# Reordered vector adds in the attention turn, filler matmuls on the tensor engine in both feed-forward phases, and a reordered slot in the last phase

A Trainium2 kernel in raw Bass, reviewed for correctness before it was run.

## The reference

~~~python
import numpy as np
import jax
import jax.numpy as jnp
def _softmax(x, axis=-1):
    return jax.nn.softmax(x, axis=axis)
def _gelu(x):
    return jax.nn.gelu(x, approximate=True)
def _silu(x):
    return jax.nn.silu(x)
def _sigmoid(x):
    return jax.nn.sigmoid(x)
def _layernorm(x, axis=-1, eps=1e-05):
    m = jnp.mean(x, axis=axis, keepdims=True)
    v = jnp.var(x, axis=axis, keepdims=True)
    return (x - m) / jnp.sqrt(v + eps)
def _scatter_add(tgt, idx, src, axis=0):
    return tgt.at[idx].add(src)
def _segment_sum(src, seg, n):
    return jax.ops.segment_sum(src, seg, n)
kernel_name = 'mk_seq_postln_d2_jaxref_r8_462d90'
def setup_inputs(seed: int=0):
    np.random.seed(seed)
    _w = jnp.asarray
    def _L0_attn_setup():
        import math
        import jax, jax.numpy as jnp
        import numpy as np
        HEADS = 16
        DIM_HEAD = 64
        NUM_NULL_KV = 2
        ATTN_SCALE = 8.0
        LN_EPS = 1e-05
        def _alibi_slopes(heads):
            start = 2.0 ** (-2.0 ** (-(math.log2(heads) - 3.0)))
            return np.array([start * start ** i for i in range(heads)], dtype=np.float32)
        def _l2norm(t):
            return t / jnp.maximum(jnp.linalg.norm(t, axis=-1, keepdims=True), 1e-12)
        key = jax.random.key(seed)
        ks = jax.random.split(key, 5)
        b, n, dim = (4, 256, 128)
        return {'x': jax.random.normal(ks[0], (b, n, dim), dtype=jnp.float32), 'gamma': jnp.ones((dim,), dtype=jnp.float32), 'w_q': jax.random.normal(ks[1], (dim, HEADS * DIM_HEAD), dtype=jnp.float32) * 0.02, 'w_kv': jax.random.normal(ks[2], (dim, 2 * HEADS * DIM_HEAD), dtype=jnp.float32) * 0.02, 'null_kv': jax.random.normal(ks[3], (HEADS, 2 * NUM_NULL_KV, DIM_HEAD), dtype=jnp.float32), 'q_scale': jnp.ones((DIM_HEAD,), dtype=jnp.float32), 'k_scale': jnp.ones((DIM_HEAD,), dtype=jnp.float32), 'w_out': jax.random.normal(ks[4], (HEADS * DIM_HEAD, dim), dtype=jnp.float32) * 0.02}
    _L0_attn_in = _L0_attn_setup()
    def _L0_ffn_setup():
        import jax, jax.numpy as jnp
        import numpy as np
        S, B, H, I, E = (64, 2, 128, 352, 8)
        key = jax.random.key(seed)
        ks = jax.random.split(key, 5)
        return {'hidden_states': jax.random.normal(ks[0], (S, B, H), dtype=jnp.float32), 'router_w': jax.random.normal(ks[1], (E, H), dtype=jnp.float32) * 0.02, 'gate_w': jax.random.normal(ks[2], (E, I, H), dtype=jnp.float32) * 0.02, 'up_w': jax.random.normal(ks[3], (E, I, H), dtype=jnp.float32) * 0.02, 'down_w': jax.random.normal(ks[4], (E, H, I), dtype=jnp.float32) * 0.02}
    _L0_ffn_in = _L0_ffn_setup()
    def _L1_attn_setup():
        import jax, jax.numpy as jnp
        import numpy as np
        import math
        EMBED_DIM = 128
        NUM_HEADS = 16
        HEAD_DIM = EMBED_DIM // NUM_HEADS
        T, N = (128, 8)
        key = jax.random.key(seed)
        k1, k2, k3, k4 = jax.random.split(key, 4)
        scale = 0.02
        x = jax.random.normal(k1, (T, N, EMBED_DIM), dtype=jnp.float32)
        q_weight = jax.random.normal(k2, (EMBED_DIM, NUM_HEADS, HEAD_DIM), dtype=jnp.float32) * scale
        v_weight = jax.random.normal(k3, (EMBED_DIM, NUM_HEADS, HEAD_DIM), dtype=jnp.float32) * scale
        out_w = jax.random.normal(k4, (EMBED_DIM, EMBED_DIM), dtype=jnp.float32) * scale
        out_b = jnp.zeros((EMBED_DIM,), dtype=jnp.float32)
        return {'x': x, 'q_weight': q_weight, 'v_weight': v_weight, 'out_w': out_w, 'out_b': out_b}
    _L1_attn_in = _L1_attn_setup()
    def _L1_ffn_setup():
        import jax, jax.numpy as jnp
        import numpy as np
        B, S, D = (2, 256, 128)
        I = 64
        E = 16
        TOP_K = 2
        def _mlp(x, wg, wu, wd):
            return jnp.einsum('bsi,id->bsd', jax.nn.silu(x @ wg) * (x @ wu), wd)
        key = jax.random.key(seed)
        ks = jax.random.split(key, 10)
        sc_d = 1.0 / np.sqrt(D)
        sc_i = 1.0 / np.sqrt(I)
        return {'x': jax.random.normal(ks[0], (B, S, D), dtype=jnp.float32), 'gate_w': jax.random.normal(ks[1], (D, E), dtype=jnp.float32) * sc_d, 'gate_b': jnp.zeros((E,), dtype=jnp.float32), 'shared_wg': jax.random.normal(ks[2], (D, I), dtype=jnp.float32) * sc_d, 'shared_wu': jax.random.normal(ks[3], (D, I), dtype=jnp.float32) * sc_d, 'shared_wd': jax.random.normal(ks[4], (I, D), dtype=jnp.float32) * sc_i, 'experts_wg': jax.random.normal(ks[5], (E, D, I), dtype=jnp.float32) * sc_d, 'experts_wu': jax.random.normal(ks[6], (E, D, I), dtype=jnp.float32) * sc_d, 'experts_wd': jax.random.normal(ks[7], (E, I, D), dtype=jnp.float32) * sc_i}
    _L1_ffn_in = _L1_ffn_setup()
    _d = {'L0_attn_x': _L0_attn_in['x'], 'L0_attn_gamma': _L0_attn_in['gamma'], 'L0_attn_w_q': _L0_attn_in['w_q'], 'L0_attn_w_kv': _L0_attn_in['w_kv'], 'L0_attn_null_kv': _L0_attn_in['null_kv'], 'L0_attn_q_scale': _L0_attn_in['q_scale'], 'L0_attn_k_scale': _L0_attn_in['k_scale'], 'L0_attn_w_out': _L0_attn_in['w_out'], 'L0_ffn_router_w': _L0_ffn_in['router_w'], 'L0_ffn_gate_w': _L0_ffn_in['gate_w'], 'L0_ffn_up_w': _L0_ffn_in['up_w'], 'L0_ffn_down_w': _L0_ffn_in['down_w'], 'L1_attn_q_weight': _L1_attn_in['q_weight'], 'L1_attn_v_weight': _L1_attn_in['v_weight'], 'L1_attn_out_w': _L1_attn_in['out_w'], 'L1_attn_out_b': _L1_attn_in['out_b'], 'L1_ffn_gate_w': _L1_ffn_in['gate_w'], 'L1_ffn_gate_b': _L1_ffn_in['gate_b'], 'L1_ffn_shared_wg': _L1_ffn_in['shared_wg'], 'L1_ffn_shared_wu': _L1_ffn_in['shared_wu'], 'L1_ffn_shared_wd': _L1_ffn_in['shared_wd'], 'L1_ffn_experts_wg': _L1_ffn_in['experts_wg'], 'L1_ffn_experts_wu': _L1_ffn_in['experts_wu'], 'L1_ffn_experts_wd': _L1_ffn_in['experts_wd']}
    _x0 = _d['L0_attn_x']
    _d['L0_attn_x'] = jax.random.normal(jax.random.fold_in(jax.random.key(seed), 1), (4, 1024, 128), dtype=_x0.dtype)
    del _x0
    return _d
def reference(L0_attn_x, L0_attn_gamma, L0_attn_w_q, L0_attn_w_kv, L0_attn_null_kv, L0_attn_q_scale, L0_attn_k_scale, L0_attn_w_out, L0_ffn_router_w, L0_ffn_gate_w, L0_ffn_up_w, L0_ffn_down_w, L1_attn_q_weight, L1_attn_v_weight, L1_attn_out_w, L1_attn_out_b, L1_ffn_gate_w, L1_ffn_gate_b, L1_ffn_shared_wg, L1_ffn_shared_wu, L1_ffn_shared_wd, L1_ffn_experts_wg, L1_ffn_experts_wu, L1_ffn_experts_wd):
    def _L0_attn_ref(x, gamma, w_q, w_kv, null_kv, q_scale, k_scale, w_out):
        import math
        import jax, jax.numpy as jnp
        import numpy as np
        HEADS = 16
        DIM_HEAD = 64
        NUM_NULL_KV = 2
        ATTN_SCALE = 8.0
        LN_EPS = 1e-05
        def _alibi_slopes(heads):
            start = 2.0 ** (-2.0 ** (-(math.log2(heads) - 3.0)))
            return np.array([start * start ** i for i in range(heads)], dtype=np.float32)
        def _l2norm(t):
            return t / jnp.maximum(jnp.linalg.norm(t, axis=-1, keepdims=True), 1e-12)
        b, n, dim = x.shape
        mu = jnp.mean(x, axis=-1, keepdims=True)
        var = jnp.mean(jnp.square(x - mu), axis=-1, keepdims=True)
        xn = (x - mu) * jax.lax.rsqrt(var + LN_EPS) * gamma
        q = (xn @ w_q).reshape(b, n, HEADS, DIM_HEAD).transpose(0, 2, 1, 3)
        kv = xn @ w_kv
        k, v = jnp.split(kv, 2, axis=-1)
        k = k.reshape(b, n, HEADS, DIM_HEAD).transpose(0, 2, 1, 3)
        v = v.reshape(b, n, HEADS, DIM_HEAD).transpose(0, 2, 1, 3)
        nkv = null_kv.reshape(HEADS, NUM_NULL_KV, 2, DIM_HEAD)
        nk = jnp.broadcast_to(nkv[:, :, 0][None], (b, HEADS, NUM_NULL_KV, DIM_HEAD))
        nv = jnp.broadcast_to(nkv[:, :, 1][None], (b, HEADS, NUM_NULL_KV, DIM_HEAD))
        k = jnp.concatenate([nk, k], axis=2)
        v = jnp.concatenate([nv, v], axis=2)
        q = _l2norm(q) * q_scale
        k = _l2norm(k) * k_scale
        sim = jnp.einsum('bhid,bhjd->bhij', q, k) * ATTN_SCALE
        j = n + NUM_NULL_KV
        rows = jnp.arange(n)
        cols = jnp.arange(j)
        dist = -jnp.abs(cols[None, :] - (rows[:, None] + NUM_NULL_KV)).astype(sim.dtype)
        slopes = jnp.asarray(_alibi_slopes(HEADS))
        sim = sim + dist[None, None] * slopes[None, :, None, None]
        causal_mask = cols[None, :] > rows[:, None] + NUM_NULL_KV
        neg = -jnp.finfo(sim.dtype).max
        sim = jnp.where(causal_mask[None, None], neg, sim)
        attn = jax.nn.softmax(sim, axis=-1)
        out = jnp.einsum('bhij,bhjd->bhid', attn, v)
        out = out.transpose(0, 2, 1, 3).reshape(b, n, HEADS * DIM_HEAD)
        return out @ w_out
    def _L0_ffn_ref(hidden_states, router_w, gate_w, up_w, down_w):
        import jax, jax.numpy as jnp
        import numpy as np
        S, B, H, I, E = (64, 2, 128, 352, 8)
        router_logits = jnp.einsum('sbh,eh->sbe', hidden_states, router_w)
        routing_indices = jnp.argmax(router_logits, axis=-1)
        out = jnp.zeros_like(hidden_states)
        for e in range(E):
            mask = (routing_indices == e)[..., None]
            xe = jnp.where(mask, hidden_states, 0.0)
            g = jnp.einsum('sbh,ih->sbi', xe, gate_w[e])
            u = jnp.einsum('sbh,ih->sbi', xe, up_w[e])
            ye = jnp.einsum('sbi,hi->sbh', jax.nn.silu(g) * u, down_w[e])
            out = out + jnp.where(mask, ye, 0.0)
        return out
    def _L1_attn_ref(x, q_weight, v_weight, out_w, out_b):
        import jax, jax.numpy as jnp
        import numpy as np
        import math
        EMBED_DIM = 128
        NUM_HEADS = 16
        HEAD_DIM = EMBED_DIM // NUM_HEADS
        T, N = (128, 8)
        head_dim = q_weight.shape[-1]
        inv_sqrt_d = 1.0 / math.sqrt(head_dim)
        q = jnp.einsum('tbm,mhd->tbhd', x, q_weight)
        k = q
        q_sq = jnp.einsum('tbhd,tbhd->tbh', q, q)
        k_sq = jnp.einsum('sbhd,sbhd->sbh', k, k)
        qk = jnp.einsum('tbhd,sbhd->tsbh', q, k)
        squared_dist = q_sq[:, None] + k_sq[None, :] - 2.0 * qk
        attn_logits = -squared_dist * inv_sqrt_d
        attn_weights = jax.nn.softmax(attn_logits, axis=1)
        A = jnp.einsum('mhd,nhd->hmn', q_weight, q_weight) * inv_sqrt_d
        XA = jnp.einsum('tbm,hmn->tbhn', x, A)
        PXA = jnp.einsum('tsbh,sbhm->tbhm', attn_weights, XA)
        Tn, Bn = (x.shape[0], x.shape[1])
        PXAV = jnp.einsum('tbhm,mhd->tbhd', PXA, v_weight).reshape(Tn, Bn, -1)
        return PXAV @ out_w.T + out_b
    def _L1_ffn_ref(x, gate_w, gate_b, shared_wg, shared_wu, shared_wd, experts_wg, experts_wu, experts_wd):
        import jax, jax.numpy as jnp
        import numpy as np
        B, S, D = (2, 256, 128)
        I = 64
        E = 16
        TOP_K = 2
        def _mlp(x, wg, wu, wd):
            return jnp.einsum('bsi,id->bsd', jax.nn.silu(x @ wg) * (x @ wu), wd)
        router_logits = jax.nn.sigmoid(x @ gate_w + gate_b)
        expert_values, expert_indices = jax.lax.top_k(router_logits, k=TOP_K)
        expert_values = expert_values / jnp.sum(expert_values, axis=-1, keepdims=True)
        hg = jnp.einsum('bsd,edi->bsei', x, experts_wg)
        hu = jnp.einsum('bsd,edi->bsei', x, experts_wu)
        all_outputs = jnp.einsum('bsei,eid->bsed', jax.nn.silu(hg) * hu, experts_wd)
        selected = jnp.take_along_axis(all_outputs, expert_indices[..., None], axis=2)
        expert_weighted = jnp.sum(expert_values[..., None] * selected, axis=2)
        return x + _mlp(x, shared_wg, shared_wu, shared_wd) + expert_weighted
    x = L0_attn_x
    x = _layernorm(x + _L0_attn_ref(x, L0_attn_gamma, L0_attn_w_q, L0_attn_w_kv, L0_attn_null_kv, L0_attn_q_scale, L0_attn_k_scale, L0_attn_w_out), axis=-1)
    x = _layernorm(x + _L0_ffn_ref(x, L0_ffn_router_w, L0_ffn_gate_w, L0_ffn_up_w, L0_ffn_down_w), axis=-1)
    x = _layernorm(x + _L1_attn_ref(x, L1_attn_q_weight, L1_attn_v_weight, L1_attn_out_w, L1_attn_out_b), axis=-1)
    x = _layernorm(x + _L1_ffn_ref(x, L1_ffn_gate_w, L1_ffn_gate_b, L1_ffn_shared_wg, L1_ffn_shared_wu, L1_ffn_shared_wd, L1_ffn_experts_wg, L1_ffn_experts_wu, L1_ffn_experts_wd), axis=-1)
    return x
_drawn_inputs = setup_inputs
def setup_inputs(seed=0):
    import zlib
    import numpy as np
    out = dict(_drawn_inputs(seed))
    spreads = {'L0_attn_gamma': (1.0, 0.2),
     'L0_attn_q_scale': (1.0, 0.6),
     'L0_attn_k_scale': (1.0, 0.6),
     'L1_attn_out_b': (0.0, 0.1),
     'L1_ffn_gate_b': (0.0, 0.1)}
    factors = {'L1_attn_q_weight': 8.0, 'L1_attn_v_weight': 8.0, 'L1_attn_out_w': 8.0}
    for name, (base, spread) in spreads.items():
        noise = np.random.default_rng([zlib.crc32(name.encode()), seed]).standard_normal(out[name].shape)
        drawn = base * np.exp(spread * noise) if base else spread * noise
        out[name] = jnp.asarray(drawn.astype(out[name].dtype))
    for name, factor in factors.items():
        out[name] = (out[name] * factor).astype(out[name].dtype)
    return out
~~~

## The kernel before

This version passed the check below.

Parts that the change does not touch are left out, as marked.

~~~python
from contextlib import ExitStack
import numpy as np
import concourse.bass as bass
from concourse import mybir
F32 = mybir.dt.float32
BF16 = mybir.dt.bfloat16
I32 = mybir.dt.int32
U32 = mybir.dt.uint32
ALU = mybir.AluOpType
ACT = mybir.ActivationFunctionType
AX = mybir.AxisListType
P = 128
NB, SEQ, D = 4, 1024, 128
TT = SEQ // P
H, DH = 16, 64
NNULL = 2
HG = 4
NG = H // HG
TURNS = NB * NG
KW = HG * DH
NKEY = SEQ + NNULL
NKT = (NKEY + P - 1) // P
Q0 = [max(0, P * j - NNULL) for j in range(NKT)]
NQ = [SEQ - q for q in Q0]
GROUP = 17
RANKS = DH - 3
ATT_SCALE = 8.0
CEN = SEQ // 2
LIFT = 40.0
EPS = 1e-5
CREDIT = 1
# ... lines 32 to 34 left out
CH = NB * P
# ... lines 36 to 39 left out
ZR = 19
GAP = TURNS * ZR * P - E0 * NB * SEQ
PAIRS = [(t, s) for t in range(NB) for s in range(t + 1, NB)]
# ... lines 43 to 50 left out
FLAT = tuple(g for g in range(NG) if width(HG * g) >= 2 * P)
BLOCKS = [[SEQ // width(HG * g + h) if g in FLAT else 1 for h in range(HG)] for g in range(NG)]
KEYS = NKT * max(sum(n) for n in BLOCKS)
TAB = KEYS + TT * HG
def constants():
# ... lines 56 to 90 left out
    rank = np.concatenate([np.tile(E0 - np.arange(E0), NB), np.tile(E1 - np.arange(E1), NB)])
# ... lines 92 to 100 left out
def build(nc, a, out):
    ctx = ExitStack()
    with ctx:
        def sb(name, shape, dt=F32, scope=ctx):
            return scope.enter_context(nc.sbuf_tensor(name, shape, dt))
        def ps(name, shape, dt=F32, scope=ctx):
            return scope.enter_context(nc.psum_tensor(name, shape, dt))
        X = sb("X", [P, TT, NB, D])
        idf = sb("idf", [P, P])
        idb = sb("idb", [P, P], BF16)
        rank = sb("rank", [P, NB * (E0 + E1)])
# ... lines 112 to 117 left out
        st_zy = ctx.enter_context(nc.semaphore("st_zy"))
        st_z, zero_ok = ctx.enter_context(nc.semaphore("st_z")), ctx.enter_context(nc.semaphore("zero_ok"))
        def chunk(t, c):
            return t[:, bass.ds(c, 1), :, :].rearrange("p a b d -> p (a b) d")
        class Norm:
            def __init__(self, name, slots=1, since=0):
                s = lambda n: ctx.enter_context(nc.semaphore(f"{name}_{n}"))
# ... lines 125 to 176 left out
        NBLK = 40
        FULL = NB * SEQ
        xg = nc.dram_tensor("xg", (E0 * FULL + GAP, D), F32).ap()
        yg = nc.dram_tensor("yg", (E0 * FULL + GAP, D), F32).ap()
# ... lines 181 to 185 left out
        ld_r, put = ctx.enter_context(nc.semaphore("ld_r")), ctx.enter_context(nc.semaphore("put"))
# ... lines 187 to 199 left out
        with ExitStack() as sc:
            def s1(name):
                spent.append(nc.alloc_semaphore(name))
# ... lines 203 to 206 left out
            GK = sb("GK", [P, NKEY], BF16, sc)
            E = sb("E", [P, TT, 2, 2, DH], BF16, sc)
# ... lines 209 to 221 left out
            xnt = nc.dram_tensor("xnt", (P, NB, TT, P), F32).ap()
# ... lines 223 to 232 left out
            R = sb("R", [P, TT, 2 * HG, 3], BF16, sc)
            RT = sb("RT", [6 * HG, SEQ], BF16, sc)
            GQ = sb("GQ", [P, 2, 2, SEQ], BF16, sc)
            QT = sb("QT", [P, 2, 2, SEQ], F32, sc)
            KT = sb("KT", [P, 2, 2, NKEY], F32, sc)
            V = sb("V", [P, 2, NKT, KW], F32, sc)
# ... lines 239 to 241 left out
            OT = sb("OT", [P, 2, SEQ], F32, sc)
            rden = sb("rden", [P, 2, 4, 4], F32, sc)
            part = sb("part", [P, 2, 2, 4, D], F32, sc)
            xtr = sb("xtr", [P, CH], F32, sc)
            flat = xtr[:, 0:4 * 4 * 3 * HG].rearrange("p (a n) -> p a n", a=4)
            warmed = xtr[:, CH - 1:CH]
            rtop = sb("rtop", [P, 2, NB], F32, sc)
            req, rkey = sb("req", [P, NB, E0], F32, sc), sb("rkey", [P, NB, E0], F32, sc)
            rhot = sb("rhot", [P, NB, E0], BF16, sc)
            rspot = sb("rspot", [P, 2, NB, E0], F32, sc)
            S = [ps(f"S{i}", [P, SEQ], F32, sc) for i in range(2)]
            O = ps("O", [P, SEQ], F32, sc)
            W = [ps(f"W{i}", [P, 512], F32, sc) for i in range(2)]
# ... lines 255 to 270 left out
            HALF_AT = {NG * (b + 1) + 1 + g: (TT // NB * b + g, b, NB * g) for b in range(NB - 1) for g in range(TT // NB)}
            STEPS = 2 * NKT
            PAST_OUT, PAST_ADD, PAST_SUM = 12, 16, 2
            def probs(p, jt):
                return Psum[:, p] if jt == 0 else Pr[(jt - 1) % 4][:]
            AT = {"P00": "0b", "P01": "0b", "P02": "1b", "P03": "2a", "N0": "3b", "T0": "4b", "V3": "4b", "P10": "5a", "P11": "5b",
# ... lines 277 to 279 left out
            BANK = dict(zip(AT, (0, 1, 1, 0, 0, 0, 1, 1, 0, 1, 0, 1, 0, 0, 1, 0, 1, 1, 0, 0, 1, 0, 1, 0, 1, 0, 0, 1, 0, 0, 1)))
            PROJ = (("P00", "P01", "P02", "P03"), ("P10", "P11", "P12", "P13"))
            NORMS, TURNED, EDGE, ROOTS = ("N0", "N1"), ("T0", "T1"), ("E0", "E1"), ("R0", "R1")
            VALS = ("V0", "V1", "V2", "V3")
            SPREAD = (("S00", "S01", "S02", "S03"), ("S10", "S11", "S12", "S13"))
            PAIR_BEFORE = {"P03": (1, 1), "N0": (1, 2), "T0": (1, 3), "V3": (1, 3), "R0": (0, 1), "S00": (0, 2), "S01": (0, 2),
                           "S02": (0, 3), "S03": (0, 3)}
            PREP_BEFORE = (("T1", "E0", ("R0", None), ("S00", "S01")), ("P00", "P02", ("P03", None), ("N0", None)))
# ... lines 288 to 302 left out
            AHEAD = 4
            AT_LAPS = {6: (2, 3), 8: (4, 5), 9: (6, 7)}
            DVE_LAPS = {4: (2, 3), 6: (4, 5), 8: (6, 7)}
            ACT_LAPS = {7: (2, 3), 8: (4, 5), 10: (6, 7)}
            def half_of(h):
                return X[:, 4 * (h % 2):4 * (h % 2) + 4, h // 2, :]
            xns0 = [xn[:], Psum[:, 1, 0, 0:CH].rearrange("p (b d) -> p b d", b=NB)]
            def bcast(ap, shape):
                return ap.broadcast_to(shape)
            block = sc.enter_context(nc.Block())
            @block.sync
            def _(sp):
# ... lines 315 to 325 left out
                load_batch(0)
                sp.dma_start(idf[:], a["c_idf"]).then_inc(ld_f, 16)
                sp.dma_start(gam[:], a["gamma"]).then_inc(ld_f, 16)
                load_weights(0, 0)
# ... lines 330 to 367 left out
            LDC, LDW = 16 * 11, 16 * 6
            @block.tensor
            def _(pe):
# ... lines 371 to 404 left out
                def norms_turned(n, c, alone):
# ... lines 406 to 408 left out
                    for u in range(4):
                        last = nc.tensor.transpose(W[BANK[k]][:, u * P:(u + 1) * P], rows_n[:, u * P:(u + 1) * P], idf[:])
                    last.then_inc(prep_mm, 1)
                def vals(n, r, j, alone):
# ... lines 413 to 444 left out
                def route_rows(n):
# ... lines 446 to 448 left out
                    for u in range(NB):
                        last = nc.tensor.transpose(W[BANK["XR"]][:, u * P:(u + 1) * P], X[:, first_tile + u, b, :], idf[:])
                    last.then_inc(prep_mm, 1)
                def route_logits(n):
# ... lines 453 to 553 left out
                def masses_turned(t, p, ahead):
# ... lines 555 to 562 left out
                    for u in range(4):
                        last = nc.tensor.transpose(W[1][:, u * P:(u + 1) * P], rows_d[:, u * P:(u + 1) * P], idf[:])
                    last.then_inc(out_mm, 1)
                def outputs(t, r, lap, p, half_, ahead):
# ... lines 567 to 615 left out
                def turned(h):
# ... lines 617 to 619 left out
                    for b in range(NB):
                        last = nc.tensor.transpose(S[h % 2][:, b * P:(b + 1) * P], xns0[h % 2][:, b, :], idf[:])
                    last.then_inc(xnt_mm, 1)
                pe.wait_ge(ld_f, 32)
                turned(0)
                turned(1)
                for s in range(STEPS + 1):
                    prepare(0, 0, 0, f"{s}a", True)
                    prepare(0, 0, 0, f"{s}b", True)
                    if s == 2:
                        pe.wait_ge(ld_c, LDC)
                        pe.wait_ge(ld_w, LDW)
                        pe.wait_ge(null_k, 1)
                        nc.tensor.transpose(O[:, 0:H * NNULL], nk2[:].rearrange("p a d -> p (a d)"), idf[0:H * NNULL, 0:H * NNULL]).then_inc(null_t, 1)
                        nc.tensor.matmul(S[0][:, 0:D], w1q[:, 0, :], w1v[:], start=True, stop=True).then_inc(g_mm, 1)
                        pe.wait_ge(lim_ok, 3)
# ... lines 636 to 652 left out
            def _(act):
# ... lines 654 to 741 left out
                def settled(h):
# ... lines 743 to 746 left out
                    else:
                        to = xnst[:, h % 2]
                        if h >= AHEAD + 2:
                            act.wait_ge(st_xn[h % 2], 16 * ((h - AHEAD) // 2))
                    nc.scalar.activation(to, S[h % 2][:, 0:CH].rearrange("p (b n) -> p b n", b=NB), ACT.Copy,
                                         scale=gam[:, 0:1]).then_inc(xnt_ok, 1)
                act.wait_ge(consts, 1)
# ... lines 754 to 778 left out
            def _(dve):
# ... lines 780 to 952 left out
                    with nc.allow_low_precision("row numbers"):
                        nc.vector.tensor_reduce(place[:, first_tile:first_tile + NB, b], rspot[:, 1], AX.X, ALU.add).then_inc(rd_ok, 1)
                def masses_out(t, p):
                    dve.wait_ge(out_mm, formed(t, p, 0))
                    hold(dve)
                    nc.vector.tensor_copy(rows_d[:], W[0][:]).then_inc(out_ev[0], 1)
                def shares_out(t, p):
                    dve.wait_ge(out_mm, formed(t, p, 1))
                    hold(dve)
                    nc.vector.reciprocal(rden[:, p], W[1][:].rearrange("p (u j x) -> p u j x", u=4, j=4)[:, :, :, 0]).then_inc(out_ev[1], 1)
                def outputs_out(t, p, half_):
                    for hh in range(2):
                        dve.wait_ge(out_mm, formed(t, p, 2 + 2 * half_ + hh))
                        if hh == 0:
                            dve.wait_ge(out_ev[1], stored(t, p, 1, 1))
                            dve.wait_ge(x_sum, PAST_SUM + 4 * t + 2 * p + half_ - 1)
                        hold(dve)
                        nc.vector.tensor_tensor(part[:, half_, hh], W[hh][:].rearrange("p (u d) -> p u d", u=4),
                                                rden[:, p, :, 2 * half_ + hh].unsqueeze(2).broadcast_to([P, 4, D]),
                                                ALU.mult).then_inc(out_ev[hh], 1)
                def gather(t, p, half_):
                    b = t // NG
                    dve.wait_ge(out_ev[0], stored(t, p, 0, half_ + 2))
                    dve.wait_ge(out_ev[1], stored(t, p, 1, half_ + 2))
                    hold(dve)
                    nc.vector.tensor_tensor(part[:, half_, 0], part[:, half_, 0], part[:, half_, 1], ALU.add).then_inc(summed, 1)
                    dve.wait_ge(summed, 4 * t + 2 * p + half_ + 1)
                    hold(dve)
                    x = X[:, 4 * half_:4 * half_ + 4, bass.ds(b, 1), :].rearrange("p u a d -> p (u a) d")
                    nc.vector.tensor_tensor(x, x, part[:, half_, 0], ALU.add).then_inc(x_sum, 1)
                def turn(t, r, ahead):
                    past = not isinstance(t, int) or t
                    for s in range(STEPS):
                        if s == 0 and past:
                            prepare(t, r, "18a")
                            add(t - 1, 1, NKT - 1)
                            gather(t - 1, 0, 0)
                            gather(t - 1, 0, 1)
                        if s in (5, 6) and past:
                            gather(t - 1, 1, s - 5)
                        if s == 1 and past:
                            masses_out(t - 1, 1)
                        if s in (3, 4) and past:
                            outputs_out(t - 1, 1, s - 3)
                        if s == 10:
                            masses_out(t, 0)
                        if s in (12, 13):
                            outputs_out(t, 0, s - 12)
                        if ahead:
                            prepare(t + 1, 1 - r, f"{s}a")
                        late = {12: (), 13: (11, 12), 16: (15,)}
                        if s and (s - 1) % NKT and s not in late:
                            add(t, (s - 1) // NKT, (s - 1) % NKT)
                        if s == 2 and past:
                            shares_out(t - 1, 1)
                        if s == 11:
                            shares_out(t, 0)
                        if ahead:
                            prepare(t + 1, 1 - r, f"{s}b")
                        for k in late.get(s, ()):
                            add(t, k // NKT, k % NKT)
                        if t in HALF_AT and s == 2:
                            route_stats(t)
                        if t in HALF_AT and s == 5:
                            route_apply(t)
                def finish(t):
                    add(t, 1, NKT - 1)
                    gather(t, 0, 0)
                    gather(t, 0, 1)
                    masses_out(t, 1)
                    shares_out(t, 1)
                    for half_ in range(2):
                        outputs_out(t, 1, half_)
                        gather(t, 1, half_)
                nc.vector.memset(zero[:], 0.0).then_inc(zero_ok, 1)
                nc.vector.memset(half[:, 0, :], -0.5)
                nc.vector.memset(half[:, 1, :], 0.5).then_inc(consts, 1)
                nc.vector.memset(ones[:], 1.0)
                nc.vector.memset(xT[:, :, 0:NNULL], 0.0).then_inc(consts, 1)
                dve.wait_ge(ld_x[0], 16)
                for h in range(2):
                    first.vector_stats(dve, half_of(h), h)
                for h in range(2):
                    first.vector_apply(dve, half_of(h), xns0[h], h)
                dve.wait_ge(ld_c, LDC)
                dve.wait_ge(ld_w, LDW)
                nc.vector.scalar_tensor_tensor(scl[:, 2:3], scl[:, 0:1], ATT_SCALE, scl[:, 1:2], ALU.mult, ALU.mult).then_inc(scale_ok, 1)
                dve.wait_ge(scale_ok, 1)
                nc.vector.tensor_scalar(sums[:, 0, 2:4], sums[:, 0, 0:2], scl[:, 2:3], scl[:, 2:3], ALU.mult, ALU.mult).then_inc(consts, 1)
                nc.vector.tensor_scalar(lim[:, 0:1], scl[:, 2:3], -1.0, None, ALU.mult).then_inc(lim_ok, 1)
                dve.wait_ge(lim_ok, 1)
                nc.vector.tensor_tensor(lim[:, 1:2], lim[:, 0:1], scl[:, 2:3], ALU.max).then_inc(lim_ok, 1)
                nc.vector.memset(rows_n[:, 0:P], 1.0)
                dve.wait_ge(lim_ok, 2)
                dve.wait_ge(ld_f, 32)
                nc.vector.tensor_scalar(rows_n[:, P:2 * P], idf[:], lim[:, 1:2], None, ALU.mult).then_inc(lim_ok, 1)
                nc.vector.tensor_tensor(nks[:, 1, :], nks[:, 0, :], nks[:, 0, :], ALU.mult).then_inc(null_ss, 1)
                dve.wait_ge(null_ss, 1)
                nc.vector.tensor_reduce(nkss[:, 0:1], nks[:, 1, :], AX.X, ALU.add).then_inc(null_ss, 1)
                dve.wait_ge(null_ss, 2)
                nc.vector.tensor_scalar(nkss[:, 0:1], nkss[:, 0:1], 1e-24, None, ALU.max).then_inc(null_ss, 1)
# ... lines 1054 to 1157 left out
        nc.all_engine_barrier()
        gu0 = sb("gu0", [P, E0, 2 * I0])
        dw0 = sb("dw0", [P, E0, NK0, D])
        gw1 = sb("gw1", [P, NE1 * I1])
        uw1 = sb("uw1", [P, NE1 * I1])
        dw1 = sb("dw1", [P, NJ1, D])
# ... lines 1164 to 1167 left out
        s2 = lambda name: ctx.enter_context(nc.semaphore(name))
        ld_g, ld_3 = s2("ld_g"), s2("ld_3")
        st_y = [s2(f"st_y{i}") for i in range(4)]
        TOK = "p (b n) -> p b n"
        with ExitStack() as sc:
            def s3(name):
                return ctx.enter_context(nc.semaphore(name))
            norms = [norm, norm1]
            nr = lambda c: c // 2
            RG = TT // NB
            steps = routes[:, E0:E0 + TT * NB]
            jays = routes[:, E0 + TT * NB:E0 + TT * NB + NBLK]
            below = routes[:, E0 + TT * NB + NBLK:].rearrange("p (e f) -> p e f", e=E0)
            xts = sb("xts0", [P, 2, CH], F32, sc)
            eq0 = sb("eq0", [P, NB, E0], F32, sc)
            key0 = sb("key0", [P, NB, E0], F32, sc)
# ... lines 1184 to 1201 left out
            B = [ps(f"B{i}", [P, 512], F32, sc) for i in range(8)]
            T, R0, RK, TOT = B[0:2], B[2:4], B[4:6], B[6:8]
            G, U, XP, HP, YP = B[0:2], B[2:4], B[4], B[5:7], B[7]
# ... lines 1205 to 1227 left out
            def _(sp):
                sp.dma_start(gu0[:], a["gu0"]).then_inc(ld_g, 16)
                sp.dma_start(dw0[:], a["dw0"]).then_inc(ld_g, 16)
                sp.dma_start(rw1[:], a["rw1"]).then_inc(ld_3, 16)
                sp.dma_start(gb1[:], a["gb1"].partition_broadcast(P)).then_inc(ld_3, 16)
                sp.dma_start(ob1[:], a["ob1"].partition_broadcast(P)).then_inc(ld_3, 16)
                for dst, src in ((gw1, "gw1"), (uw1, "uw1"), (dw1, "dw1"), (sel1, "c_sel1")):
                    sp.dma_start(dst[:], a[src].bitcast(dst.dtype)).then_inc(ld_3, 16)
                sp.wait_ge(cnt, 9)
# ... lines 1237 to 1249 left out
                    if j >= 6:
                        store(j - 6, (j - 6) % 4)
                for i in range((NBLK - 8) // 4):
                    for r in range(4):
                        load(4 * i + (r + 8), r)
                        store(4 * i + (r + 2), (r + 2) % 4)
                for j in range(NBLK - 6, NBLK):
                    store(j, j % 4)
            @block.tensor
            def _(pe):
                def turned(c):
                    pe.wait_ge(norms[c % 2].done, nr(c) + 1)
                    if c >= 2:
                        pe.wait_ge(t_ok, c - 1)
                    for b in range(NB):
                        last = nc.tensor.transpose(T[c % 2][:, b * P:(b + 1) * P], X[:, NB * c + b, NB - 1, :], idf[:])
                    last.then_inc(t_mm, 1)
                def logits(c):
                    pe.wait_ge(t_ok, c + 1)
                    if c >= 2:
                        pe.wait_ge(pick, 5 * c - 8)
                    for b in range(NB):
                        last = nc.tensor.matmul(R0[c % 2][:, b * E0:(b + 1) * E0], xts[:, c % 2, b * P:(b + 1) * P], rw0[:],
                                                start=True, stop=True)
                    last.then_inc(r0_mm, 1)
                def ranks(c):
                    pe.wait_ge(pick, 5 * c + 5)
                    if c >= 2:
                        pe.wait_ge(rk_ok, c - 1)
                        pe.wait_ge(hold_ok, c - 1)
                    hot = hot0[:, c % 2].rearrange("p b e -> p (b e)")
                    nc.tensor.matmul(RK[c % 2][:, 0:NB * E0], tri[:, 0, :], hot, start=True, stop=False)
                    for b in range(1, NB):
                        nc.tensor.matmul(RK[c % 2][:, b * E0:NB * E0], tri[:, 1, :], hot[:, 0:(NB - b) * E0],
                                         start=False, stop=b == NB - 1)
                    for b in range(NB):
                        last = nc.tensor.matmul(TOT[c % 2][:, 0:E0], tri[:, 1, :], hot[:, b * E0:(b + 1) * E0],
                                                start=b == 0, stop=b == NB - 1)
                    last.then_inc(rk_mm, 1)
                for c in range(RG + 2):
                    if c < RG:
                        turned(c)
                    if 1 <= c <= RG:
                        logits(c - 1)
                    if c >= 2:
                        ranks(c - 2)
                pe.wait_ge(ld_g, 32)
                pe.wait_ge(cnt, 9)
                pe.wait_ge(hold_ok, RG)
                pe.wait_ge(rk_ok, RG)
                def turn(j, ph, lap):
                    pe.wait_ge(ld_xb[ph], 16 * (lap + 1))
                    since(pe, x_ev, j)
                    nc.tensor.transpose(XP[:, 0:P], xb[:, ph, :], idf[:]).then_inc(x_mm, 1)
                def expert(j):
                    return pe.value_load(e_of[0:1, bass.ds(j, 1)], min_val=0, max_val=E0 - 1)
                def gate_up(j, ph):
                    e = expert(j)
                    pe.wait_ge(x_ev, j + 1)
                    since(pe, hid_ok, j - 1)
                    w = gu0[:, bass.ds(e, 1), :].rearrange("p a n -> p (a n)")
                    nc.tensor.matmul(G[ph % 2][:, 0:I0], xbt[:, ph % 2, :], w[:, 0:I0], start=True, stop=True).then_inc(g_mm2, 1)
                    nc.tensor.matmul(U[ph % 2][:, 0:I0], xbt[:, ph % 2, :], w[:, I0:], start=True, stop=True).then_inc(u_mm, 1)
                def turn_hid(j, ph):
                    pe.wait_ge(hid_ok, j + 1)
                    since(pe, h_ev, j - 1)
                    for k, (at, n) in enumerate(KB0):
                        last = nc.tensor.transpose(HP[ph % 2][0:n, k * P:(k + 1) * P], hid[:, ph % 2, at:at + n], idf[:])
                    last.then_inc(h_mm, 1)
                def down(j, ph):
                    e = expert(j)
                    pe.wait_ge(h_ev, j + 1)
                    since(pe, y_ev, j)
                    for k, (at, n) in enumerate(KB0):
                        last = nc.tensor.matmul(YP[:, 0:D], hts[0:n, ph % 2, k, :],
                                                dw0[0:n, bass.ds(e, 1), k, :].rearrange("p a d -> p (a d)"),
                                                start=k == 0, stop=k == NK0 - 1)
                    last.then_inc(dn, 1)
                def step(s, ph, lap):
                    if real(s + 1):
                        gate_up(s + 1, (ph + 1) % 4)
                    if real(s + 2):
                        turn(s + 2, (ph + 2) % 4, lap(2))
                    if real(s):
                        turn_hid(s, ph)
                    if real(s - 1):
                        down(s - 1, (ph + 3) % 4)
                steady(pe, step)
            @block.scalar
            def _(act):
                for c in range(RG):
                    act.wait_ge(t_mm, c + 1)
                    if c >= 2:
                        act.wait_ge(r0_mm, c - 1)
                    nc.scalar.copy(xts[:, c % 2, :], T[c % 2][:]).then_inc(t_ok, 1)
                def step(s, ph, lap):
                    if real(s + 1):
                        j, k = s + 1, (ph + 1) % 2
                        act.wait_ge(g_mm2, j + 1)
                        since(act, hid_ok, j - 1)
                        nc.scalar.activation(sg[:, k, :], G[k][:, 0:I0], ACT.Silu).then_inc(sil, 1)
# ... lines 1351 to 1439 left out
        with ExitStack() as sc:
            def s4(name):
                return ctx.enter_context(nc.semaphore(name))
            n2, n4 = (lambda c: 1 + c), (lambda c: 1 + c)
            NP = len(PAIRS)
            yin = sb("yin", [P, 2, NB, D], F32, sc)
            XT = sb("XT", [P, 2, CH], F32, sc)
            comb1 = sb("comb1", [3 * NE1, 2, CH], BF16, sc)
            xts = sb("xts", [P, CH], F32, sc)
            sg = sb("sg", [P, 2, CH], F32, sc)
            hid = sb("hid", [P, 3, CH], F32, sc)
            ys = sb("ys", [P, CH], F32, sc)
            dif = sb("dif", [P, NP, D], F32, sc)
            sqd = sb("sqd", [P, NP, D], F32, sc)
# ... lines 1454 to 1459 left out
            o1 = sb("o1", [P, NB, D], F32, sc)
            ots1 = sb("ots1", [P, CH], F32, sc)
            x2 = sb("x2", [P, NB, D], F32, sc)
            y1 = sb("y1", [P, NB, D], F32, sc)
# ... lines 1464 to 1471 left out
            w3 = sb("w3", [P, NB, 3, NE1], BF16, sc)
            raw = sb("raw", [P, 2, CH], F32, sc)
            xs = sb("xs", [P, NB, D], F32, sc)
            G = [ps(f"G3{i}", [P, CH], F32, sc) for i in range(2)]
            U = [ps(f"U3{i}", [P, CH], F32, sc) for i in range(2)]
            M = ps("M3", [P, CH], F32, sc)
            Y = ps("Y3", [P, CH], F32, sc)
            W = ps("W3", [P, 2, CH], F32, sc)
            T = W[:, 0, :].rearrange("p (b n) -> p b n", b=NB)
            Y1 = W[:, 1, :].rearrange("p (b n) -> p b n", b=NB)
            QV = W[:].rearrange("p k n -> p (k n)").rearrange("p (b n) -> p b n", b=NB)
            R = W[:, 1, 0:NB * E1].rearrange("p (b e) -> p b e", b=NB)
            C = W[0:3 * NE1, 0, 0:CH // 2].bitcast(BF16)
            T5 = Y1
            ROWS = [min(P, NE1 * I1 - P * j) for j in range(NJ1)]
# ... lines 1487 to 1499 left out
            LAG, LEAD = 2, 3
            KS = NJ1 * TT
# ... lines 1502 to 1520 left out
            def _(pe):
                def rows_turned(c):
# ... lines 1523 to 1525 left out
                    for b in range(NB):
                        last = nc.tensor.transpose(T[:, b, :], x2[:, b, :], idf[:])
                    last.then_inc(x2_mm, 1)
                def project(c):
# ... lines 1530 to 1535 left out
                def sums_turned(c):
# ... lines 1537 to 1540 left out
                    for b in range(NB):
                        last = nc.tensor.transpose(T[:, b, :], o1[:, b, :], idf[:])
                    last.then_inc(o_mm, 1)
                def form(c):
# ... lines 1545 to 1551 left out
                def normed_turned(c):
# ... lines 1553 to 1556 left out
                    for b in range(NB):
                        last = nc.tensor.transpose(T[:, b, :], X[:, c, b, :], idf[:])
                    last.then_inc(x3_mm, 1)
                def route(c):
# ... lines 1561 to 1563 left out
                    wait_some(pe, x5_ok, c - 1)
                    for b in range(NB):
                        last = nc.tensor.matmul(R[:, b, :], XT[:, c % 2, b * P:(b + 1) * P], rw1[:], start=True, stop=True)
                    last.then_inc(r_mm, 1)
                def combine(c):
                    pe.wait_ge(w3_ok, 3 * c + 3)
                    pe.wait_ge(x3_ok, c + 1)
                    pe.wait_ge(ots_ok, c + 1)
                    pe.wait_ge(x2_ok, min(c + 2, TT))
                    for b in range(NB):
                        last = nc.tensor.transpose(C[:, b * P:(b + 1) * P],
                                                   w3[:, b, :, :].rearrange("p a e -> p (a e)"), idb[:])
                    last.then_inc(c_mm, 1)
                def gate_up(c, j):
                    n, k = ROWS[j], NJ1 * c + j
                    if j == 0:
                        pe.wait_ge(x3_ok, c + 1)
                    wait_some(pe, prod_ok, k - 1)
                    for w, o in ((gw1, G), (uw1, U)):
                        last = nc.tensor.matmul(o[k % 2][0:n, :], w[:, j * P:j * P + n], XT[:, c % 2, :], start=True, stop=True)
                    last.then_inc(gu5, 1)
                def share(c, j):
                    k = NJ1 * c + j
                    if j == 0:
                        pe.wait_ge(c_ok, c + 1)
                    wait_some(pe, hid5_ok, k)
                    nc.tensor.matmul(M[:], sel1[:, j, :], comb1[:, c % 2, :], start=True, stop=True).then_inc(m5, 1)
                def down(k):
                    c, j = k // NJ1, k % NJ1
                    if j == 0:
                        wait_some(pe, ys5_ok, c)
                    pe.wait_ge(hid5_ok, k + 1)
                    nc.tensor.matmul(Y[:], dw1[0:ROWS[j], j, :], hid[0:ROWS[j], k % 3, :], start=j == 0,
                                     stop=j == NJ1 - 1).then_inc(dn5, 1)
                def last_turned(c):
                    pe.wait_ge(ys5_ok, c + 1)
                    pe.wait_ge(qv_ok, min(c + 3, TT))
                    pe.wait_ge(yb_ok, min(c + 2, TT))
                    pe.wait_ge(lg_ok, min(c + 2, TT))
                    wait_some(pe, x5_ok, c)
                    for b in range(NB):
                        last = nc.tensor.transpose(T5[:, b, :], ys[:, b * P:(b + 1) * P], idf[:])
                    last.then_inc(y5_t, 1)
                def slot(u, j):
                    n, i = net_slot(u, j)
                    k = NJ1 * n + i
                    if live(n):
                        gate_up(n, i)
                    if j == 0 and live(u - 1):
                        form(u - 1)
                    if i == 0 and live(n):
                        combine(n)
                    if 0 <= k - LAG < KS:
                        down(k - LAG)
                    if j == 0 and live(u):
                        rows_turned(u)
                    if live(n):
                        share(n, i)
                    if j == 1 and live(u):
                        project(u)
                    if j == 8 and live(u - 2):
                        last_turned(u - 2)
                    if j == 2 and live(u - 1):
                        normed_turned(u - 1)
                    if j == 3 and live(u - 1):
                        route(u - 1)
                    if j == 8 and live(u):
                        sums_turned(u)
                pe.wait_ge(ld_3, 16 * 7)
                periods(slot)
            @block.scalar
            def _(act):
                def rows_normed(c):
                    wait_some(act, yb_pre, c)
                    wait_some(act, x2_mm, c)
                    norm.scalar_apply(act, X[:, c], x2, n2(c))
                def rows_home(c):
                    act.wait_ge(x2_mm, c + 1)
                    wait_some(act, qv_mm, c)
                    nc.scalar.copy(xts[:].rearrange(TOK, b=NB), T).then_inc(x2_ok, 1)
                def queries_values(c):
                    act.wait_ge(qv_mm, c + 1)
                    wait_some(act, pr_ok, 2 * c)
                    wait_some(act, dif_ok, c)
                    nc.scalar.copy(qv[:].rearrange("p a b d -> p b a d"),
                                   QV.rearrange("p b (a d) -> p b a d", a=2)).then_inc(qv_ok, 1)
                def squares(c):
                    act.wait_ge(dif_ok, c + 1)
                    wait_some(act, dist_ok, c)
                    nc.scalar.activation(sqd[:], dif[:], ACT.Square).then_inc(sqd_ok, 1)
                def exponentials(c):
                    act.wait_ge(dist_ok, c + 1)
                    act.wait_ge(init, 3)
                    wait_some(act, wn_ok, c)
                    at = 0
                    for t in range(NB - 1):
                        n = NB - 1 - t
                        w = dist[:, at:at + n, :]
                        nc.scalar.activation(wf[:, t, t + 1:NB, :], w, ACT.Exp, scale=-(DH1 ** -0.5))
                        last = nc.scalar.activation(wf[:, t + 1:NB, t, :], w, ACT.Exp, scale=-(DH1 ** -0.5))
                        at += n
                    last.then_inc(wf_ok, 1)
                def sums_home(c):
                    act.wait_ge(o_mm, c + 1)
                    wait_some(act, y_mm, c)
                    nc.scalar.copy(ots1[:].rearrange(TOK, b=NB), T).then_inc(ots_ok, 1)
                def normed_home(c):
                    act.wait_ge(x3_mm, c + 1)
                    if c >= 2:
                        act.wait_ge(gu5, NJ1 * (c - 1))
                        act.wait_ge(r_mm, c - 1)
                    nc.scalar.copy(XT[:, c % 2, :].rearrange(TOK, b=NB), T).then_inc(x3_ok, 1)
                def sigmoids(c):
                    act.wait_ge(lg_ok, c + 1)
                    wait_some(act, ex1_ok, c)
                    nc.scalar.activation(sc1[:, 1], sc1[:, 0], ACT.Exp, scale=-1.0).then_inc(ex_ok, 1)
                def shares_home(c):
                    act.wait_ge(c_mm, c + 1)
                    if c >= 2:
                        act.wait_ge(m5, NJ1 * (c - 1))
# ... lines 1684 to 1904 left out
def layout(x):
# ... lines 1906 to 1908 left out
    wkv = x["L0_attn_w_kv"].reshape(D, 2, NG, KW)
    down = x["L0_ffn_down_w"].transpose(0, 2, 1)
    dw0 = np.zeros((P, E0 * NK0, D), np.float32)
    for e in range(E0):
        for k, (at, rows) in enumerate(KB0):
            dw0[:rows, e * NK0 + k] = down[e, at:at + rows]
    both = lambda ew, sw: np.concatenate([ew, sw[None]], axis=0)
    gate = both(x["L1_ffn_experts_wg"], x["L1_ffn_shared_wg"]).transpose(1, 0, 2).reshape(D, NE1 * I1)
# ... lines 1917 to 1923 left out
    return {
        "x": f(x["L0_attn_x"].reshape(NB, TT, P, D).transpose(2, 1, 0, 3)),
        "gamma": f(x["L0_attn_gamma"].reshape(P, 1)),
        "q_scale": f(np.tile(x["L0_attn_q_scale"], 2).reshape(P, 1)), "k_scale": f(np.tile(x["L0_attn_k_scale"], 2).reshape(P, 1)),
# ... lines 1928 to 1931 left out
        "rw0": f(x["L0_ffn_router_w"].T),
        "gu0": f(np.concatenate([x["L0_ffn_gate_w"], x["L0_ffn_up_w"]], axis=1).transpose(2, 0, 1)),
        "dw0": dw0.reshape(P, E0, NK0, D),
        "w1_q": f(q1), "w1_q_t": f(q1.T), "w1_v": f(x["L1_attn_v_weight"].reshape(D, H1 * DH1)),
        "w1_o": f(x["L1_attn_out_w"].T), "ob1": f(x["L1_attn_out_b"]),
        "rw1": f(x["L1_ffn_gate_w"]), "gb1": f(x["L1_ffn_gate_b"]),
        "gw1": f(gate), "uw1": f(up), "dw1": dw1,
    }
def kernel(**inputs):
# ... lines 1941 to 1947 left out
    for name, arr in data.items():
        arrays[f"in_{name}"] = arr
        aps[name] = nc.dram_tensor(f"in_{name}", arr.shape, _mybir.dt.from_np(arr.dtype), kind="ExternalInput").ap()
    out = nc.dram_tensor("out", (P, TT, NB, D), F32, kind="ExternalOutput").ap()
# ... lines 1952 to 1955 left out
~~~

## The change

The change shortens the kernel by smoothing the vector engine's load near the end of an attention turn and by keeping the tensor engine's clock up. Some probability-sum adds move behind the preparation work of steps 13 to 16. Unread fp32 identity matmuls run just before the first expert phase, before the last phase, and in an early gap of the last phase. In the last phase's slot, `down` is issued before `combine`, so ready work is not queued behind a wait on the combine weights.

~~~diff
--- before.py
+++ after.py
@@ -999,9 +999,9 @@
                         if s in (12, 13):
                             outputs_out(t, 0, s - 12)
                         if ahead:
                             prepare(t + 1, 1 - r, f"{s}a")
-                        late = {12: (), 13: (11, 12), 16: (15,)}
+                        late = {12: (), 13: (11,), 14: (), 15: (12, 13), 16: (14, 15)}
                         if s and (s - 1) % NKT and s not in late:
                             add(t, (s - 1) // NKT, (s - 1) % NKT)
                         if s == 2 and past:
                             shares_out(t - 1, 1)
@@ -1296,8 +1296,10 @@
                 pe.wait_ge(ld_g, 32)
                 pe.wait_ge(cnt, 9)
                 pe.wait_ge(hold_ok, RG)
                 pe.wait_ge(rk_ok, RG)
+                for _ in range(7):
+                    nc.tensor.matmul(U[0][:], idf[:], gu0[:, 0, 0:512], start=True, stop=True)
                 def turn(j, ph, lap):
                     pe.wait_ge(ld_xb[ph], 16 * (lap + 1))
                     since(pe, x_ev, j)
                     nc.tensor.transpose(XP[:, 0:P], xb[:, ph, :], idf[:]).then_inc(x_mm, 1)
@@ -1610,27 +1612,33 @@
                     if live(n):
                         gate_up(n, i)
                     if j == 0 and live(u - 1):
                         form(u - 1)
+                    if 0 <= k - LAG < KS:
+                        down(k - LAG)
                     if i == 0 and live(n):
                         combine(n)
-                    if 0 <= k - LAG < KS:
-                        down(k - LAG)
                     if j == 0 and live(u):
                         rows_turned(u)
                     if live(n):
                         share(n, i)
                     if j == 1 and live(u):
                         project(u)
+                    if (u, j) == (0, 1):
+                        keep_warm(9)
                     if j == 8 and live(u - 2):
                         last_turned(u - 2)
                     if j == 2 and live(u - 1):
                         normed_turned(u - 1)
                     if j == 3 and live(u - 1):
                         route(u - 1)
                     if j == 8 and live(u):
                         sums_turned(u)
+                def keep_warm(n):
+                    for _ in range(n):
+                        nc.tensor.matmul(M[:], idf[:], gw1[:, 0:CH], start=True, stop=True)
                 pe.wait_ge(ld_3, 16 * 7)
+                keep_warm(11)
                 periods(slot)
             @block.scalar
             def _(act):
                 def rows_normed(c):
~~~

## The check

The check is the build for the chip, then a run in the instruction-level simulator with its race detector on. The run must end, and the outputs must be finite and agree with the reference within bounds. The ways it can end:

A. it passes
B. a data race: two accesses to the same memory (SBUF, PSUM or DRAM) that nothing orders, a PSUM bank conflict among them
C. a semaphore race: a wait that different increments can meet, or an increment or clear that is not ordered with a wait and can change what the wait sees
D. deadlock or hang: instructions wait on each other for ever, whether the build finds the cycle, the simulator stops, or the run times out
E. NaN or inf turns up in an output or on the way
F. wrong values: finite, but they differ from the reference by more than the check allows
G. a read of memory that was never written or still holds another tile's data, or an access out of bounds
H. the build refuses the kernel: no space, an operand or instruction that the hardware rules do not allow, or a check of the builder such as low-precision accumulation
I. the chip stops the program with an error

## The review, before the run

**Order of the adds.** NKEY = 1026 gives NKT = 9 and STEPS = 18. Step s normally adds k = s-1, skipping k = 0 and 9.
- Old order: 13→(11, 12), 14→13, 15→14, 16→15, 17→16.
- New order: 13→11, 15→(12, 13), 16→(14, 15), 17→16.

Each k still appears once, in ascending order, and k = 17 still falls in the next turn or `finish`. That keeps 16 adds per turn, as `PAST_ADD = 16` expects. Counts computed from (t, p, jt) therefore still name the same add. Two adds back to back on one sum were already present at step 13, so that read-after-write is already handled.

**Ring of four `Pr` tiles.** `Pr[(jt - 1) % 4]` puts k = 12 and k = 16 in slot 2, and k = 13 and k = 17 in slot 3. Exponential 16 must wait for add 12, which now runs in DVE step 15 instead of step 13. A cycle would need DVE `prepare` at 14a–15b to depend on exponential 16. With two score buffers, tensor work labelled 15 should need exponentials only up to 15. Exponential 15 needs add 11, which is still in step 13. Add 14 is next needed by the following turn. The Scalar engine's wait on this ring is not shown, so this is the least trusted place. A wait met only through DVE progress would become a race, and a later dependency would become a hang.

**First warm-up, `U[0]`.** `U = B[2:4]` is the same bank pair as `R0`. The router logits there are read by the vector engine. `ranks(1)` waits for `pick >= 10` (RG = 2), while the reuse rule `5 * c - 8` says two picks per tile already release R0. The tensor engine has passed that wait. `gu0[:, 0, 0:512]` lies within 704 columns and is covered by `pe.wait_ge(ld_g, 32)` for two DMAs. The output is 128 by 512 fp32, exactly one bank. `gate_up(0)` overwrites it with `start=True`, and readers wait on `u_mm` from that later matmul.

**Warm-up in `M`.** `gw1[:, 0:CH]` is 512 of 1088 columns. The wait `16 * 7` matches the seven loads on `ld_3`. Allocation order puts M in bank 4, formerly `XP`. The tensor engine already waited for the last `x_ev` in `gate_up`, so even an absent phase barrier would not expose that bank. At (u, j) = (0, 1) the network has no live tile: `normed_turned` for tile 0 comes only at u = 1, j = 2. No share is in M then. The indices are Python integers (`min(c + 2, TT)`, `ROWS[j]`), so the tuple comparison cannot fire in a runtime loop.

**Same-engine overwrites.** Repeated `start=True, stop=True` writes are on one engine. The Trainium skill's PSUM page says matmuls complete in program order and PSUM writes land in issue order. Existing code relies on this by incrementing only on the `last` matmul of a group. No accumulation group is open in either bank, so clearing written bits harms nothing. No semaphore is incremented by the fillers.

**`down` before `combine`.** At i = 0, k = 9n, so `down(k - 2)` has j = 7 and no `ys5_ok` wait. It needs `hid5_ok >= k - 1`. In the previous slot `share` already waited for `hid5_ok` at k-1, so the move adds no blocking. It writes Y, whereas `combine` writes C in W's first bank. The other T users (`rows_turned`, `normed_turned`, `sums_turned`) keep their place relative to `combine`.

**Uninitialised reads and numerics.** `idf`, `gu0` and `gw1` are loaded in full before use and hold finite values. Filler outputs are never read. Sums run in the same order, so no rounding changes.

**Build.** fp32 matmuls with 512 moving columns already exist in `gate_up`. `keep_warm` is defined before `periods(slot)` calls it.

Chances: A 91%, B 3%, C 1%, D 3%, E 0.3%, F 0.7%, G 0.4%, H 0.5%, I 0.1%.
Forecast: A.

## The result

The version passed the check.

## An earlier try

An earlier version of this change failed with a data race:

~~~text
PsumBankConflict: PSUM bank conflict (core 0): PE WRITE(B5) and the earlier DVE READ(B5) both use PSUM bank 5, partitions 0-31, and nothing orders them: the earlier instruction is DVE instruction #1415 and engine PE is only synchronized with DVE instructions through #1410. Two engines may not access one 2048-byte PSUM bank within the same 32-partition quadrant at the same time, reads included and whether or not their bytes overlap (here partitions 0-127 on DVE and 0-127 on PE): the bank is one single-ported RAM per partition and the hardware does not arbitrate. On trn2 the NEFF runs to completion and NRT reports TRAINIUM_NC_ERROR_TYPE_PSUM_COLLISION (NRT_EXEC_COMPLETED_WITH_ERR, code 1004), a colliding read can return corrupted data and a colliding Activation or DVE write is mostly dropped; measured for every pairing of a PE write, an Activation read or write and a DVE read or write in one block, clean across quadrants and across banks. Order the two with a semaphore wait, or put them on different banks. (neuron-cc's scheduler fences such pairs, in a pass concourse does not run; Tile serializes the accesses to each PSUM bank.)
[cut]
~~~

From that version to this one:

~~~diff
--- before.py
+++ after.py
@@ -1288,23 +1288,23 @@
                     last.then_inc(rk_mm, 1)
                 for c in range(RG + 2):
                     if c < RG:
                         turned(c)
                     if 1 <= c <= RG:
                         logits(c - 1)
                     if c >= 2:
                         ranks(c - 2)
                 pe.wait_ge(ld_g, 32)
-                for _ in range(9):
-                    nc.tensor.matmul(HP[0][:], idf[:], gu0[:, 0, 0:512], start=True, stop=True)
                 pe.wait_ge(cnt, 9)
                 pe.wait_ge(hold_ok, RG)
                 pe.wait_ge(rk_ok, RG)
+                for _ in range(7):
+                    nc.tensor.matmul(U[0][:], idf[:], gu0[:, 0, 0:512], start=True, stop=True)
                 def turn(j, ph, lap):
                     pe.wait_ge(ld_xb[ph], 16 * (lap + 1))
                     since(pe, x_ev, j)
                     nc.tensor.transpose(XP[:, 0:P], xb[:, ph, :], idf[:]).then_inc(x_mm, 1)
                 def expert(j):
                     return pe.value_load(e_of[0:1, bass.ds(j, 1)], min_val=0, max_val=E0 - 1)
                 def gate_up(j, ph):
                     e = expert(j)
                     pe.wait_ge(x_ev, j + 1)
@@ -1607,22 +1607,22 @@
                         last = nc.tensor.transpose(T5[:, b, :], ys[:, b * P:(b + 1) * P], idf[:])
                     last.then_inc(y5_t, 1)
                 def slot(u, j):
                     n, i = net_slot(u, j)
                     k = NJ1 * n + i
                     if live(n):
                         gate_up(n, i)
                     if j == 0 and live(u - 1):
                         form(u - 1)
+                    if 0 <= k - LAG < KS:
+                        down(k - LAG)
                     if i == 0 and live(n):
                         combine(n)
-                    if 0 <= k - LAG < KS:
-                        down(k - LAG)
                     if j == 0 and live(u):
                         rows_turned(u)
                     if live(n):
                         share(n, i)
                     if j == 1 and live(u):
                         project(u)
                     if (u, j) == (0, 1):
                         keep_warm(9)
                     if j == 8 and live(u - 2):
~~~

## Which parts matter

Each of these was run through the same check:

- the change without its part at lines 1003 to 1003 (from `late = {12: (), 13: (11, 12), 16: (15,)}`) of the kernel before: passed the check
- the change without its part at lines 1300 to 1300 (from `def turn(j, ph, lap):`) of the kernel before: passed the check

## Why

**First fillers.** This is the place the earlier try decides. It wrote `HP[0]`. With `HP = B[5:7]` that is B5, and with `RK = B[4:6]` B5 is also `RK[1]`, the ranks of tile 1 (RG = 8 // 4 = 2).

In that version the fillers stood straight after `pe.wait_ge(ld_g, 32)`, which is a load wait. The last wait on routing results before them was `pe.wait_ge(pick, 5 * c + 5)` inside `ranks(1)`, and that comes before `ranks(1)` writes RK[1]. Nothing after that write waited for the vector engine's read of it. The tool reported exactly this: "PE WRITE(B5) and the earlier DVE READ(B5)", with PE synchronized only through #1410 while the read is #1415.

For these fillers this version changes the place and the bank, and cuts their number from nine to seven; it also moves `down` ahead of `combine`, which the earlier try did not. The fillers stand after `pe.wait_ge(hold_ok, RG)` and `pe.wait_ge(rk_ok, RG)`. These are the same counters that `ranks` would use to guard reuse of RK and TOT, but its guards sit under `if c >= 2`, which RG = 2 never reaches. So the waits after the loop are the only ones that release those banks.

The target is also now `U[0]`, which is B2, earlier `R0[0]`. `ranks(1)` passed `pick >= 10` before that point, after both tiles' picks. `gate_up(0)` follows on the same engine with `start=True`, and its own `u_mm` increment releases the result, so filler values are never taken for up-projections. Columns 352 to 511 of the bank keep filler data, but `gate_up` writes only `0:I0` and the matching gate read shown is `[:, 0:I0]`. No run separates the two repairs. B5 behind the waits, or B2 in front of them, is not run.

**Last-phase fillers.** `keep_warm(11)` reads `gw1` after `pe.wait_ge(ld_3, 16 * 7)`, and seven DMAs increment `ld_3`. `keep_warm(9)` runs at (u, j) = (0, 1). The first real write of M is `share(0, 0)`. The first `gate_up` waits for `x3_ok`, which needs `normed_turned(0)` at (1, 2) on the same in-order engine, so no share can be in M yet. The same call in a slot where the network already has a live tile, with no wait on `hid5_ok`, could overwrite shares still being read (not run).

**`down` ahead of `combine`.** NE1 * I1 = 1088 gives NJ1 = 9. At i = 0, `down(k - 2)` waits for `hid5_ok >= k - 1`. `share` for index k - 1 already waited for that value one slot earlier. It is not the j = 0 case that waits on `ys5_ok`. It writes Y, while `combine` writes C in W, so no bank or blocking wait is added.

**Adds.** The new table delays adds 12 and 13 to step 15 and add 14 to step 16. All 16 still run once per turn, in ascending order, so counts and rounding order stay. The tight spots are the ring slots: k = 12 and 16 share `Pr[2]`, and k = 13 and 17 share `Pr[3]`. Exponentials 16 and 17 may therefore start later. The change without this part passed, and the full change passed, so both orders are sound in the simulator. The scalar engine's ring wait is left out above, so which line orders it is not shown.

**What is not settled.** The change without the first fillers also passed, so they are not needed for correctness. No run drops the last-phase parts alone. Whether M takes the physical bank of the former XP rests on allocation order and is not shown. If it does, the tensor engine had passed `x_ev` for every block before that phase.

## On a chip

The pass leaves open whether the fillers actually keep the array at its fast clock: the Trainium skill's "TensorE: Matmul & The Clock Gate" says the clock follows a free-running activity window of about 3.4 µs. Nothing shown measures time on a chip for this version.

## The review in hindsight

The forecast was right. The deciding step for the first fillers was checking the bank's previous owner: "`U = B[2:4]` is the same bank pair as `R0`", followed by "The tensor engine has passed that wait". That is the check the earlier try lacked, since HP[0] and RK[1] are both B5.

It cites "the reuse rule `5 * c - 8`", rightly, as evidence of which picks release R0. That guard runs only for c >= 2, and RG = 2 means it never executes here, so it is a hint about intent, not an ordering. The ordering for B2 comes from `pick >= 10`. The `hold_ok` and `rk_ok` waits stand directly in front of the fillers, and the review did not mention them. Those waits cover the vector engine's reads of the RK and TOT banks.

The `down` argument, that `share` had already waited for the same `hid5_ok` value, was worked out with numbers and holds. The place it trusted least, the `Pr` ring, raised no complaint in the full run. The run without that part keeps the old order, so it says nothing about the new one.

## What to carry to other kernels

When filler work is given a scratch PSUM bank, list every earlier name of that bank and find a wait or a draining barrier that precedes the filler and covers the last access by another engine under each name; the `ld_g` load wait here does not count. Check that reuse guards inside a loop actually execute for the real trip count, because with few trips the waits after the loop may be the only ones that release the bank. The earlier try put the fillers ahead of those waits on a bank still being read, and failed with a bank conflict although nothing reads the fillers' results.
